# A change to a kernel

A Trainium2 kernel in raw Bass. Each change is traced through the code before it is run; then its result is given, and at the end why.

## The inputs

From the reference program:

~~~python
kernel_name = 'mk_adaln_d1_jaxref_r8_563a82'
_drawn_inputs = setup_inputs
def setup_inputs(seed: int=0):
    np.random.seed(seed)
    _w = jnp.asarray
    def _L0_attn_setup():
        import jax, jax.numpy as jnp
        import numpy as np
        D_HEAD = 64
        MASK_FILL = -1000000.0
        key = jax.random.key(seed)
        ks = jax.random.split(key, 5)
        batch, seq, d_model, n_heads, d_head = (4, 256, 128, 16, D_HEAD)
        bound_qkv = float(np.sqrt(6.0 / (d_model + n_heads * d_head)))
        bound_out = float(np.sqrt(6.0 / (d_head + n_heads * d_model)))
        return {'resid': jax.random.normal(ks[0], (batch, seq, d_model), dtype=jnp.float32), 'W_Q': jax.random.uniform(ks[1], (d_model, n_heads, d_head), jnp.float32, -bound_qkv, bound_qkv), 'W_K': jax.random.uniform(ks[2], (d_model, n_heads, d_head), jnp.float32, -bound_qkv, bound_qkv), 'W_V': jax.random.uniform(ks[3], (d_model, n_heads, d_head), jnp.float32, -bound_qkv, bound_qkv), 'W_out': jax.random.uniform(ks[4], (d_head, n_heads, d_model), jnp.float32, -bound_out, bound_out), 'b_out': jnp.zeros((d_model,), dtype=jnp.float32)}
    _L0_attn_in = _L0_attn_setup()
    def _L0_ffn_setup():
        import jax, jax.numpy as jnp
        import numpy as np
        from jax import lax
        D = 128
        H = 512
        E = 8
        TOPK = 2
        key = jax.random.key(seed)
        ks = jax.random.split(key, 7)
        s = 0.02
        return {'x': jax.random.normal(ks[0], (2, 256, D), dtype=jnp.float32), 'W1': jax.random.normal(ks[1], (E, D, H), dtype=jnp.float32) * s, 'b1': jnp.zeros((E, H), dtype=jnp.float32), 'W2': jax.random.normal(ks[2], (E, H, D), dtype=jnp.float32) * s, 'b2': jnp.zeros((E, D), dtype=jnp.float32), 'Wr': jax.random.normal(ks[3], (D, E), dtype=jnp.float32) * s, 'br': jnp.zeros((E,), dtype=jnp.float32)}
    _L0_ffn_in = _L0_ffn_setup()
    _L0_c = _w((lambda *s: np.random.randn(*s).astype(np.float32) * 0.05)(16, 128))
    _L0_wmod = _w((lambda *s: np.random.randn(*s).astype(np.float32) * 0.05)(128, 6 * 128) * 128 ** (-0.5))
    _d = {'L0_attn_resid': _L0_attn_in['resid'], 'L0_attn_W_Q': _L0_attn_in['W_Q'], 'L0_attn_W_K': _L0_attn_in['W_K'], 'L0_attn_W_V': _L0_attn_in['W_V'], 'L0_attn_W_out': _L0_attn_in['W_out'], 'L0_attn_b_out': _L0_attn_in['b_out'], 'L0_ffn_W1': _L0_ffn_in['W1'], 'L0_ffn_b1': _L0_ffn_in['b1'], 'L0_ffn_W2': _L0_ffn_in['W2'], 'L0_ffn_b2': _L0_ffn_in['b2'], 'L0_ffn_Wr': _L0_ffn_in['Wr'], 'L0_ffn_br': _L0_ffn_in['br'], 'L0_c': _L0_c, 'L0_wmod': _L0_wmod}
    _x0 = _d['L0_attn_resid']
    _d['L0_attn_resid'] = jax.random.normal(jax.random.fold_in(jax.random.key(seed), 1), (16, 512, 128), dtype=_x0.dtype)
    del _x0
    return _d
def setup_inputs(seed=0):
    import zlib
    import numpy as np
    out = dict(_drawn_inputs(seed))
    spreads = {'L0_attn_b_out': (0.0, 0.338),
     'L0_ffn_b1': (0.0, 0.8),
     'L0_ffn_b2': (0.0, 0.487),
     'L0_ffn_br': (0.0, 0.46)}
    factors = {'L0_attn_W_Q': 8.0,
     'L0_attn_W_K': 8.0,
     'L0_attn_W_V': 4.134,
     'L0_attn_W_out': 4.081,
     'L0_ffn_W1': 5.97,
     'L0_ffn_W2': 5.39,
     'L0_ffn_Wr': 3.655}
    for name, (base, spread) in spreads.items():
        noise = np.random.default_rng([zlib.crc32(name.encode()), seed]).standard_normal(out[name].shape)
        drawn = base * np.exp(spread * noise) if base else spread * noise
        out[name] = jnp.asarray(drawn.astype(out[name].dtype))
    for name, factor in factors.items():
        out[name] = (out[name] * factor).astype(out[name].dtype)
    return out
~~~

## The kernel

This version passes the check below. Parts that the changes do not touch are left out, as marked.

~~~python
from contextlib import ExitStack
import concourse.bass as bass
from concourse import mybir
F32 = mybir.dt.float32
F32R = mybir.dt.float32r
ALU = mybir.AluOpType
ACT = mybir.ActivationFunctionType
AX = mybir.AxisListType
ds = bass.ds
P = 128
EPS = 1e-5
NEG = -1e30
# ... lines 13 to 16 left out
ROW_AT = {3: 0, 2: 512, 0: 896, 1: 1024}
ROW_IN_BANK = {3: 0, 2: 0, 0: 384, 1: 0}
# ... lines 19 to 30 left out
AHEAD = [[], [2, 3], [2, 3], [2, 3], [2, 3], [2], [], [2]]
def ahead_before(e):
    return sum(len(AHEAD[i]) for i in range(e))
def adaln_moe_kernel(nc, resid, W_Q, W_K, W_V, W_out, b_out, W1, b1, W2, b2, Wr, br, c_in, wmod, out):
    B, S, D = resid.shape
    NH, DH = W_Q.shape[1], W_Q.shape[2]
    E, _, H = W1.shape
    NT = S // P
    NP = NH // 2
    HC = H // P
    QK = NH * DH
    SCALE = float(DH) ** -0.5
    assert D == P and S == 512 and DH == 64 and NP == 8 and E == 8 and HC == 4 and B >= 4
    with ExitStack() as ctx:
        def sb(name, shape, dt=F32, at=ctx):
            return at.enter_context(nc.sbuf_tensor(name, shape, dt))
        def sem(name):
            return ctx.enter_context(nc.semaphore(name))
# ... lines 49 to 53 left out
        S_BANK = [s_banks[0:2], s_banks[2:4], [spare, g_bank]]
# ... lines 55 to 72 left out
        def pair(per, b, p):
            return per * NP * b + per * p
        def wait_alone(engine, semaphore, count):
            engine.wait_ge(semaphore, count)
            engine.nop(nofuse=True)
# ... lines 78 to 82 left out
        def batches_from_middle(engine, front, rear, middle):
# ... lines 84 to 88 left out
            def onward(b, first, last):
                rear(b, middle, first, last)
                for p in range(middle + 1, NP):
# ... lines 92 to 100 left out
            upto(B - 1, False, True)
            onward(B - 1, False, True)
        def turned(u, first_bank):
            two = banks[:, first_bank:first_bank + 2, :]
            if u < 2:
                return (probs_T[:, u, 0:1024].rearrange("p (j a s) -> p j a s", a=2, s=DH),
                        two.rearrange("p a (j s) -> p j a s", s=DH))
            return (probs_T[:, :, 1024:1280].rearrange("p h (r a s) -> p h r a s", a=2, s=DH),
                    two[:, :, 0:256].rearrange("p a (h r s) -> p h r a s", h=2, s=DH))
        side = banks[:, 4:6, 256:512].rearrange("p a (t s) -> p t a s", s=DH)
        def in_halves(x):
            return x.rearrange("p (t a s) -> p t a s", a=2, s=DH)
        def before(b, p):
            return (b, p - 1) if p > 0 else (b - 1, NP - 1)
        def two_before(b, p):
            return before(*before(b, p))
        def three_before(b, p):
            return before(*two_before(b, p))
        def after(b, p):
            return (b, p + 1) if p < NP - 1 else (b + 1, 0)
        x_in = sem("x_in")
        with ExitStack() as pa:
            def sa(name, shape, dt=F32):
                return sb(name, shape, dt, pa)
            wq = [sa("wq_hi", [P, QK], F32R), sa("wq_lo", [P, QK], F32R)]
            wk = [sa("wk_hi", [P, QK], F32R), sa("wk_lo", [P, QK], F32R)]
# ... lines 127 to 132 stand in the diff
            probs_T = sa("probs_T", [P, 2, HEAD_COLS])
            attn_T = sa("attn_T", [P, S])
            o_part = sa("o_part", [P, S])
            mask_w = sa("mask_w", [P, 512])
            z_hi = sa("z_hi", [P, NP, S], F32R)
            z_lo = sa("z_lo", [P, NP, S], F32R)
            v_sb = sa("v_sb", [P, NT, QK])
            probs = sa("probs", [P, 2, 2, HEAD_COLS])
        with ExitStack() as pb:
            def sbb(name, shape, dt=F32):
                return sb(name, shape, dt, pb)
            assert QK == 2 * H and H == S and H == HC * D and 2 * HEAD_COLS == 5 * H
            w1_hi = sbb("w1_hi", [P, E, H], F32R)
            w1_lo = sbb("w1_lo", [P, E, H], F32R)
            w2_hi = sbb("w2_hi", [P, E, HC, D], F32R)
            w2_lo = sbb("w2_lo", [P, E, HC, D], F32R)
            hidden = sbb("hidden", [P, 2, HC, S])
            hid_lo = sbb("hid_lo", [P, 2, HC, S], F32R)
            hid_hi = sbb("hid_hi", [P, 2, HC, S], F32R)
            w_rows = sbb("w_rows", [P, E, S])
            y_w = sbb("y_w", [P, S])
            acc = sbb("acc", [P, S])
            def sa(name, shape, dt=F32):
                return sb(name, shape, dt, pb)
            h_hi = sa("h_hi", [P, S], F32R)
            h_lo = sa("h_lo", [P, S], F32R)
            bo_col = sa("bo_col", [P, 1])
            neg_max = sa("neg_max", [P, 2, 8])
            denom = sa("denom", [P, 2, 8])
            rdenom = sa("rdenom", [P, 2, 8])
            raw_w = [v_sb[:, i, :] for i in range(3)]
            raw_wo = hidden[:, 1, 2:4, :].rearrange("p c s -> p (c s)")
            zv = probs[:, 1, :, :].rearrange("p b n -> p (b n)")
            wmod_sb = zv[:, 0:6 * D]
            c_rows = zv[0:B, 1024:1024 + D]
            b1_rows = zv[0:E * HC, 1152:1152 + P]
            b2_rows = zv[0:E, 1600:1600 + D]
            c_cols = zv[:, 1280:1280 + B]
            e_c = zv[:, 1312:1312 + B]
            e1_c = zv[:, 1344:1344 + B]
            sig_c = zv[:, 1376:1376 + B]
            silu_c = zv[:, 1408:1408 + B]
            g_sign = [hidden[:, 1, 1, 0:B], hidden[:, 1, 1, 32:32 + B]]
            g_mag = [hidden[:, 1, 1, 64:64 + B], hidden[:, 1, 1, 96:96 + B]]
            flat_w = [tuple(w[:, :] for w in pair_w) for pair_w in (wq, wk, wv)]
            flat_w.append(tuple(w[:, :, :].rearrange("p n d -> p (n d)") for w in wo))
            w_raw = sa("w_raw", [P, E, H])
            logits = sa("logits", [P, NT, E])
            logits_T = sa("logits_T", [P, P])
            top = sa("top", [P, NT, E])
            chosen = sa("chosen", [P, NT, E])
            shifted = sa("shifted", [P, NT, E])
            expd = sa("expd", [P, NT, E])
            kept = sa("kept", [P, NT, E])
            w_now = sa("w_now", [P, NT, E])
            w_sum = sa("w_sum", [P, NT])
            w_rsum = sa("w_rsum", [P, NT])
            w_T = sa("w_T", [NT * E, P])
            w_kept = nc.dram_tensor("w_kept", [B, E, S], F32)
            acc_gated = sa("acc_gated", [P, S])
            y_result = sa("y_result", [P, NT, D])
# ... lines 194 to 238 left out
            exp_c = sem("exp_c")
            dve_chain = sem("dve_chain")
            c_ok = sem("c_ok")
            silu_ok = sem("silu_ok")
            mod_ok = sem("mod_ok")
            mod_ps = sem("mod_ps")
            gates_ok = sem("gates_ok")
            b_ok = sem("b_ok")
            w_split = sem("w_split")
            first_rounded = sem("first_rounded")
            first_split = sem("first_split")
            qk_ps = sem("qk_ps")
            s_ps = sem("s_ps")
            t_ps = sem("t_ps")
            z_ps = sem("z_ps")
            v_ps = sem("v_ps")
            lnT_ps = sem("lnT_ps")
            o_ps = sem("o_ps")
            oT_ps = sem("oT_ps")
            q_hi = sem("q_hi")
            k_hi = sem("k_hi")
            t_act = sem("t_act")
            p_exp = sem("p_exp")
            v_done = sem("v_done")
            h_full = sem("h_full")
            h_rounded = sem("h_rounded")
# ... lines 265 to 270 stand in the diff
            rden = sem("rden")
            z_done = sem("z_done")
            ln_stat = sem("ln_stat")
            ln_mv = sem("ln_mv")
            ln_xn = sem("ln_xn")
            h_rest = sem("h_rest")
            o_gated = sem("o_gated")
            x_mid = sem("x_mid")
            p_norm = sem("p_norm")
            ln_eps = sem("ln_eps")
            ln_rstd = sem("ln_rstd")
            with nc.Block() as block:
                @block.sync
                def _(sp):
                    def body(b, first, last):
                        if not last:
                            sp.wait_ge(x_in, 16 * b + 16)
                            sp.dma_start(x_all[:, ds((b + 1) * NT, NT), :],
                                         resid[ds(b + 1, 1)].rearrange("b (t p) d -> p (b t) d", p=P))\
                                .then_inc(x_in, 16)
                    sp.dma_start(c_rows, c_in).then_inc(load_c, 16)
                    sp.dma_start(x_all[:, 0:NT, :], resid[0].rearrange("(t p) d -> p t d", p=P)).then_inc(x_in, 16)
                    sp.dma_start(wmod_sb, wmod).then_inc(load_mod, 16)
                    for i, src in enumerate((W_Q, W_K)):
                        sp.dma_start(raw_w[i][:, 0:P], src.rearrange("d h c -> d (h c)")[:, 0:P]).then_inc(load_first[i], 16)
                    sp.dma_start(b1_rows, b1.rearrange("e (c p) -> (e c) p", p=P)).then_inc(load_b, 16)
# ... lines 297 to 338 left out
                def _(pool):
                    def inv_std(b):
                        wait_alone(pool, ln_mv, NT * b + NT)
                        pool.tensor_scalar(var_eps[:, :], meanvar[:, :, 1], EPS, 1.0, ALU.add, ALU.mult)\
# ... lines 343 to 357 left out
                    for half in range(2):
                        pool.dma_start(raw_wo[half * DH:(half + 1) * DH, :].rearrange("p (n d) -> p n d", n=NP),
                                       wo_v[half]).then_inc(load_w[3], 16)
                    pool.dma_start(bo_col[:, :], b_out.rearrange("(d o) -> d o", o=1)).then_inc(load_kept, 16)
                    pool.dma_start(br_b[:, :], br.partition_broadcast(P)).then_inc(load_kept, 16)
                    pool.dma_start(wr_sb[:, :], Wr).then_inc(load_kept, 16)
                    pool.wait_ge(load_kept, 48)
                    def router_inv_std(b):
                        wait_alone(pool, r_mv, NT * b + NT)
                        pool.tensor_scalar(var_eps[:, :], meanvar[:, :, 1], EPS, 1.0, ALU.add, ALU.mult).then_inc(r_eps, 1)
                        pool.wait_ge(r_eps, b + 1)
                        pool.tensor_tensor(rstd[:, :], var_eps[:, :], neg_half[:, :], ALU.pow).then_inc(r_rstd, 1)
                    def summed(b, e):
                        return (E - 1) * b + e
                    def add_expert(b, e):
                        wait_alone(pool, y_weighted, expert(b, e) + 1)
                        if e > 1:
                            wait_alone(pool, y_summed, summed(b, e - 1))
                        pool.tensor_tensor(acc[:, :], acc[:, :], y_w[:, :], ALU.add).then_inc(y_summed, 1)
                    def body(b, first, last):
                        for p in range(NP):
                            if p == 2 and not last:
                                inv_std(b + 1)
                            if p == 2 and last:
                                router_inv_std(0)
                            wait_alone(pool, rden, pair(1, b, p) + 1)
                            for h in range(2):
                                for r in ROW_ORDER:
                                    at, n = ROW_AT[r], (r + 1) * P
                                    part = probs[:, p % 2, h, at:at + n]
# ... lines 388 to 393 stand in the diff
                            add_expert(b - 1, E - 1)
                        if not last:
                            router_inv_std(b + 1)
                        if first:
                            pool.wait_ge(oT_ps, B)
                        for e in range(1, E - 2 if last else E - 1):
                            add_expert(b, e)
                    batches(pool, experts)
                @block.tensor
                def _(pe):
                    def split_product(ps, a, b):
                        pe.matmul(ps, a[0], b[0], start=True, stop=False)
                        pe.matmul(ps, a[1], b[0], start=False, stop=False)
                        return pe.matmul(ps, a[0], b[1], start=False, stop=True)
                    h_cols = (h_hi[:, :], h_lo[:, :])
                    def project_q(b, p):
                        pe.wait_ge(h_rest, b + 1)
                        if not isinstance(b, int) or b > 0 or p > 0:
                            pe.wait_ge(q_lo, pair(1, b, p))
                        cols = slice(p * P, (p + 1) * P)
                        split_product(q_bank, (wq[0][:, cols], wq[1][:, cols]), h_cols).then_inc(qk_ps, 1)
                    def project_k(b, p):
                        if not isinstance(b, int) or b > 0 or p > 0:
                            pe.wait_ge(k_lo, pair(1, b, p))
                        cols = slice(p * P, (p + 1) * P)
                        split_product(k_bank, (wk[0][:, cols], wk[1][:, cols]), h_cols).then_inc(qk_ps, 1)
                    def turn_beside(tiles):
                        for t, tile in enumerate(tiles):
                            for half in range(2):
                                own = slice(half * DH, (half + 1) * DH)
                                mm = pe.transpose(side[:, t, half, :], tile[own, :], ident[own, own])
                        return mm
# ... lines 426 to 431 stand in the diff
                            pe.wait_ge(k_lo, pair(1, b, p) + 1)
                        if young and not begin:
                            pe.wait_ge(s_masked, (2, 6, 8)[u])
# ... lines 435 to 440 stand in the diff
                            for q, k, start, stop in ((q_hi2, k_hi2, True, False), (q_lo2, k_hi2, False, False),
                                                      (q_hi2, k_lo2, False, True)):
                                for h in range(2):
                                    own = slice(h * DH, (h + 1) * DH)
                                    mm = pe.matmul(S_BANK[u][h][:, at:at + n], q[own, p % 2, rows],
                                                   k[own, p % 2, 0:n], start=start, stop=stop)
                        mm.then_inc(s_ps, 1)
                    T_HEAD = [(0, r) for r in range(4)] + [(1, r) for r in range(1, 4)] + [(3, 3)]
                    T_UNITS = [[(h, c, r, j * DH) for j, (c, r) in enumerate(T_HEAD)] for h in range(2)]
                    T_UNITS.append([(h, 2, r, (2 * h + r - 2) * DH) for h in range(2) for r in (2, 3)])
                    def transposes(b, p, u, first_bank):
                        for h, c, r, at in T_UNITS[u]:
                            src = ROW_AT[r] + c * P
                            for half in range(2):
                                own = slice(half * DH, (half + 1) * DH)
                                mm = pe.transpose(banks[:, first_bank + half, at:at + DH],
                                                  probs[own, p % 2, h, src:src + P], ident[own, own])
                        mm.then_inc(t_ps, 1)
                    def weigh_values(b, p, bank=z_bank):
                        pe.wait_ge(t_dve, pair(2, b, p) + 2)
                        pe.wait_ge(t_act, pair(1, b, p) + 1)
                        pe.wait_ge(v_done, 8 * b + 4 + 4 * (p // 4))
                        for c in range(NT):
                            for h in range(2):
                                n = S - c * P
                                hc = (2 * p + h) * DH
                                mm = pe.matmul(bank[h * DH:(h + 1) * DH, c * P:S], v_sb[:, c, hc:hc + DH],
                                               probs_T[:, h, KEY_AT[c]:KEY_AT[c] + n], start=(c == 0), stop=(c == NT - 1))
                        mm.then_inc(z_ps, 1)
                    def values(b, p, n, i):
# ... lines 471 to 473 left out
                        pe.wait_ge(s_masked, pair(8, b, p) + (7, 2)[n])
                        toks, cols = slice(t * P, (t + 1) * P), slice(half * 512, half * 512 + 512)
                        split_product(V_BANK[n], (h_hi[:, toks], h_lo[:, toks]),
                                      (wv[0][:, cols], wv[1][:, cols])).then_inc(v_ps, 1)
                    def project_out(b, half, masked, part=range(4), bank=o_bank):
                        pe.wait_ge(z_done, pair(1, b, 4 * half + 4))
                        pe.wait_ge(s_masked, masked)
                        for i in part:
                            p, begin, end = 4 * half + i, i == 0, i == 3
                            pe.matmul(bank, wo[0][:, p, :], z_hi[:, p, :], start=begin, stop=False)
# ... lines 484 to 522 left out
                    def first_chunk(b, e, c, begin):
                        if not begin:
                            pe.wait_ge(hid, HC * expert(b, e - 1) + c + 1)
                        cols = slice(c * P, (c + 1) * P)
# ... lines 527 to 535 left out
                    def second_layer(b, e, young):
                        y_bank = y_banks[e % 2]
                        if not young:
                            pe.wait_ge(y_weighted, expert(b, e) - 1)
                        for c in range(HC):
                            pe.wait_ge(hid_lo_ok, HC * expert(b, e) + c + 1)
                            hi, lo = hid_hi[:, e % 2, c, :], hid_lo[:, e % 2, c, :]
                            pe.matmul(y_bank, w2_hi[:, e, c, :], hi, start=(c == 0), stop=False)
                            pe.matmul(y_bank, w2_lo[:, e, c, :], hi, start=False, stop=False)
                            mm = pe.matmul(y_bank, w2_hi[:, e, c, :], lo, start=False, stop=(c == HC - 1))
                        mm.then_inc(y_ps, 1)
                    def sum_T(b):
                        pe.wait_ge(y_gated, b + 1)
                        for t in range(NT):
                            mm = pe.transpose(out_bank[:, t * P:(t + 1) * P], acc_gated[:, t * P:(t + 1) * P],
                                              ident[:, :])
                        mm.then_inc(out_ps, 1)
                    def body(b, first, last):
                        for p in range(NP):
                            begin, young = first and p == 0, first and p < 2
                            has_next = not (last and p == NP - 1)
                            prev, prev2, nxt = before(b, p), two_before(b, p), after(b, p)
                            done = pair(8, b, p)
                            now = chunks(p, first, last)
                            put = chunk_banks(p, first, last)
                            if p > 0 and 1 in chunk_banks(p - 1, first, last):
                                pe.wait_ge(v_done, 8 * b + chunks(p - 1, first, last)[-1] + 1)
                            if p == 0 and not first:
                                pe.wait_ge(v_done, 8 * b + 1)
                            if p == 3 and not first:
# ... lines 566 to 578 stand in the diff
                            scores(b, p, 2, begin, young)
                            if not young:
                                weigh_values(*prev2)
                            if begin:
                                pe.wait_ge(w_split, 1)
                            if has_next:
                                project_q(*nxt)
                            if begin:
                                pe.wait_ge(w_split, 2)
                            if has_next:
                                pe.wait_ge(s_masked, done + 1)
                                project_k(*nxt)
                            if first and p == 1:
                                pe.wait_ge(w_split, 3)
                            if first and p == 6:
                                pe.wait_ge(w_split, 4)
                            for n, i in enumerate(now):
                                if n > 1:
                                    pe.wait_ge(v_done, 8 * b + now[n - 2] + 1)
                                values(b, p, put[n], i)
                            if p == 2 and not first:
                                project_out(b - 1, 1, done + 2)
                            if p == 6 and not last:
                                project_out(b, 0, done + 2)
                            if p == 7 and last:
                                pe.wait_ge(s_masked, done + 1)
                                router_logits(0, k_bank)
                                project_out(b, 0, done + 2, range(2))
                            if not begin:
                                pe.wait_ge(s_masked, done + 6)
# ... lines 609 to 614 left out
                                wait_alone(pe, p_norm, pair(8, *prev) + 8)
# ... lines 616 to 618 left out
                                wait_alone(pe, s_masked, done + 8)
                                transposes(*prev, 0, T_PAIR[0])
                                if not young:
                                    pe.wait_ge(z_done, pair(1, *prev))
                                if has_next:
                                    pe.wait_ge(q_lo, pair(1, *nxt) + 1)
# ... lines 625 to 664 left out
                    project_out(end, 0, pair(8, end, NP), range(2, 4))
                    weigh_values(end, NP - 2, banks[:, 4, :])
# ... lines 667 to 672 left out
                    wait_alone(pe, p_norm, pair(8, end, NP))
                    transposes(end, NP - 1, 2, T_PAIR_END[2])
                    wait_alone(pe, hid, 2)
                    transposes(end, NP - 1, 0, T_PAIR_END[0])
                    wait_alone(pe, z_done, pair(1, end, NP - 1))
                    transposes(end, NP - 1, 1, T_PAIR_END[1])
                    pe.wait_ge(o_half, B)
                    first_chunk(0, 0, 3, True)
                    weigh_values(end, NP - 1, banks[:, 6, :])
# ... lines 682 to 685 left out
                    project_out(end, 1, pair(8, end, NP), bank=s_banks[3])
# ... lines 687 to 725 left out
                    for half in range(2):
                        cols = slice(half * 2 * P, (half + 1) * 2 * P)
# ... lines 728 to 743 left out
                def _(act):
# ... lines 745 to 750 left out
                    def round_q(b, p, reused):
                        act.wait_ge(qk_ps, pair(2, b, p) + 1)
                        if reused:
                            act.wait_ge(s_ps, pair(3, b, p) - 3)
                        act.activation(q_hi2[:, p % 2, :], q_bank, ACT.Copy).then_inc(q_hi, 1)
                    def round_k(b, p):
                        act.wait_ge(qk_ps, pair(2, b, p) + 2)
                        act.activation(k_hi2[:, p % 2, :], k_bank, ACT.Copy).then_inc(k_hi, 1)
                    def evac_T(b, p, begin, first_bank=T_PAIR[1]):
                        act.wait_ge(t_ps, pair(3, b, p) + T_PLACE[1])
                        if not begin:
                            act.wait_ge(z_ps, pair(1, b, p))
                        act.activation(*turned(1, first_bank), ACT.Copy).then_inc(t_act, 1)
                    def exponentials(b, p, h, u, rows=None):
                        for i, r in enumerate(UNITS[u]):
                            if rows is not None and r not in rows:
                                continue
                            at, n, col = ROW_AT[r], (r + 1) * P, 4 * h + r
                            act.wait_ge(s_masked, pair(8, b, p) + masked_at(h, u) + i + 1)
                            part = probs[:, p % 2, h, at:at + n]
                            act.activation(part, part, ACT.Exp, bias=neg_max[:, p % 2, col:col + 1], scale=-1.0,
                                           accum_out=denom[:, p % 2, col:col + 1]).then_inc(p_exp, 1)
                    def round_h(b):
                        act.wait_ge(h_full, b + 1)
                        if not isinstance(b, int) or b > 0:
                            act.wait_ge(qk_ps, pair(2, b, 0))
                        act.activation(h_hi[:, :], hf[:, :], ACT.Copy).then_inc(h_rounded, 1)
                    def round_z(b, p, bank=z_bank):
                        act.wait_ge(z_ps, pair(1, b, p) + 1)
# ... lines 780 to 786 left out
                    def values_out(b, n, i):
                        cols = slice((i // 4) % 2 * 512, (i // 4) % 2 * 512 + 512)
                        act.wait_ge(v_ps, 8 * b + i + 1)
                        act.activation(v_sb[:, i % 4, cols], V_BANK[n], ACT.Copy).then_inc(v_done, 1)
                    def round_weights(i):
                        (hi, lo), raw, load = flat_w[i], (raw_w + [raw_wo])[i], load_w[i]
                        begin = P if i < 2 else 0
                        act.wait_ge(load, 32 if i == 3 else 16)
                        act.activation(hi[:, begin:QK], raw[:, begin:QK], ACT.Copy).then_inc(w_rounded, 1)
# ... lines 796 to 825 left out
                    def router_round_h(b):
# ... lines 827 to 829 left out
                        else:
                            act.wait_ge(qk_ps, 2 * NP * B)
# ... lines 832 to 846 left out
                    def hidden_chunk(b, e, c, young):
                        act.wait_ge(hid_ps, HC * expert(b, e) + c + 1)
                        if not young:
# ... lines 850 to 852 left out
                    def round_chunk(b, e, c, young):
                        act.wait_ge(hid, HC * expert(b, e) + c + 1)
                        if not young:
                            act.wait_ge(y_ps, expert(b, e - 1))
                        act.activation(hid_hi[:, e % 2, c, :], hidden[:, e % 2, c, :], ACT.Copy).then_inc(hid_hi_act, 1)
                    def round_ahead(b, e, c, young):
                        act.wait_ge(hid, HC * expert(b, e) + c + 1)
                        if not young:
                            act.wait_ge(y_ps, expert(b, e - 1))
                        act.activation(hid_hi[:, e % 2, c, :], hidden[:, e % 2, c, :], ACT.Copy).then_inc(hid_hi_ahead, 1)
                    def front(b, p, first, last):
                        begin = first and p == 0
                        has_next = not (last and p == NP - 1)
                        prev, nxt = before(b, p), after(b, p)
                        now = chunks(p, first, last)
                        exponentials(b, p, 0, 0)
                        exponentials(b, p, 1, 0)
                        if begin:
                            round_q(*nxt, False)
                            round_k(*nxt)
                        exponentials(b, p, 0, 1)
                        exponentials(b, p, 1, 1, [2])
                        if not (first and p < 2):
                            round_z(*two_before(b, p))
                        if has_next and not begin:
                            round_q(*nxt, True)
                        exponentials(b, p, 1, 1, [0])
                        if has_next and not begin:
                            round_k(*nxt)
                        if not has_next:
                            round_w(1, 0)
                            round_w(1, 1)
                        put = chunk_banks(p, first, last)
                        if now:
                            values_out(b, put[0], now[0])
                        exponentials(b, p, 0, 2)
                    def rear(b, p, first, last):
                        begin = first and p == 0
                        prev = before(b, p)
                        now = chunks(p, first, last)
# ... lines 893 to 898 stand in the diff
                        if p == 5 and last:
                            act.wait_ge(t_dve, pair(2, *prev) + 1)
                            router_h_evac(0, in_halves(hf[:, :]), side)
                        if p == 6 and not last:
                            round_h(b + 1)
# ... lines 904 to 910 stand in the diff
                            round_weights(3)
                    batches_from_middle(act, front, rear, 2)
                    for e in range(2, 4):
                        round_w(1, e)
                    half_out(B - 1)
                    for e in range(4, 6):
                        round_w(1, e)
                    round_z(B - 1, NP - 2, banks[:, 4, :])
                    logit_exp(0)
                    hidden_chunk(0, 0, 0, True)
                    hidden_chunk(0, 0, 1, True)
                    round_w(1, 6)
                    evac_T(B - 1, NP - 1, False, T_PAIR_END[1])
                    hidden_chunk(0, 0, 2, True)
                    round_w(1, 7)
                    round_z(B - 1, NP - 1, banks[:, 6, :])
                    weights_out(0, s_banks[2])
                    round_chunk(0, 0, 0, True)
                    round_chunk(0, 0, 1, True)
                    hidden_chunk(0, 0, 3, True)
                    round_w(2, 0)
                    act.wait_ge(o_ps, 2 * B)
                    def experts(b, first, last):
                        for e in range(E):
                            young = first and e < 2
                            if first and e == 0:
                                continue
                            if first:
                                round_w(2, e)
                            hidden_chunk(b, e, 0, young)
# ... lines 941 to 944 left out
                            hidden_chunk(b, e, 1, young)
                            if e == 7 and first:
                                router_round_h(b + 1)
                            round_chunk(b, e, 0, young)
                            hidden_chunk(b, e, 2, young)
                            if e == 7 and not first and not last:
                                router_round_h(b + 1)
                            round_chunk(b, e, 1, young)
                            hidden_chunk(b, e, 3, young)
# ... lines 954 to 959 left out
                            if first:
                                for c in AHEAD[e]:
                                    round_ahead(b, e, c, young)
# ... lines 963 to 972 left out
                def _(dve):
# ... lines 974 to 992 left out
                    def rest_q(b, p):
                        dve.wait_ge(q_hi, pair(1, b, p) + 1)
                        dve.tensor_tensor(q_lo2[:, p % 2, :], q_bank, q_hi2[:, p % 2, :].bitcast(F32),
                                          ALU.subtract).then_inc(q_lo, 1)
                    def rest_k(b, p):
                        dve.wait_ge(k_hi, pair(1, b, p) + 1)
                        dve.tensor_tensor(k_lo2[:, p % 2, :], k_bank, k_hi2[:, p % 2, :].bitcast(F32),
                                          ALU.subtract).then_inc(k_lo, 1)
                    def evac_T(b, p, u, begin, first_bank):
                        dve.wait_ge(t_ps, pair(3, b, p) + T_PLACE[u])
                        if not begin:
                            dve.wait_ge(z_ps, pair(1, b, p))
                        dve.tensor_copy(*turned(u, first_bank)).then_inc(t_dve, 1)
                    def mask_and_max(b, p, h, u):
                        wait_alone(dve, s_ps, pair(3, b, p) + u + 1)
                        for r in UNITS[u]:
                            at, n, col = ROW_AT[r], (r + 1) * P, ROW_IN_BANK[r]
                            dve.tensor_tensor_reduce(out=probs[:, p % 2, h, at:at + n],
                                                     in0=S_BANK[u][h][:, col:col + n],
                                                     in1=mask_w[:, 512 - n:512], scale=-SCALE, scalar=BIG,
                                                     op0=ALU.add, op1=ALU.min,
                                                     accum_out=neg_max[:, p % 2, 4 * h + r:4 * h + r + 1])\
                                .then_inc(s_masked, 1)
                    def invert_sums(b, p):
                        dve.wait_ge(p_exp, pair(8, b, p) + 8)
                        dve.reciprocal(rdenom[:, p % 2, :], denom[:, p % 2, :]).then_inc(rden, 1)
                    def rest_z(b, p, bank=z_bank):
                        dve.wait_ge(z_rounded, pair(1, b, p) + 1)
                        dve.tensor_tensor(z_lo[:, p, :], bank, z_hi[:, p, :].bitcast(F32), ALU.subtract)\
                            .then_inc(z_done, 1)
                    def gate_attention(b, bank=o_bank):
# ... lines 1024 to 1027 left out
                        dve.scalar_tensor_tensor(out=attn_T[:, :], in0=bank, scalar=gate_cols[:, 0, ds(b, 1)],
                                                 in1=o_part[:, :], op0=ALU.mult, op1=ALU.add).then_inc(o_gated, 1)
                    def add_attention(b, bank=None):
                        dve.wait_ge(oT_ps, b + 1)
                        xs = x_all[:, ds(b * NT, NT), :]
                        if bank is None:
                            xs, turned_o = xs.rearrange("p t (a s) -> p t a s", s=DH), side
                        else:
                            turned_o = bank.rearrange("p (t d) -> p t d", t=NT)
                        dve.tensor_tensor(xs, turned_o, xs, ALU.add).then_inc(x_mid, 1)
# ... lines 1038 to 1046 left out
                    def split_weights(i):
                        (hi, lo), raw = flat_w[i], (raw_w + [raw_wo])[i]
                        begin = P if i < 2 else 0
                        dve.wait_ge(w_rounded, i + 1)
                        dve.tensor_tensor(lo[:, begin:QK], raw[:, begin:QK], hi[:, begin:QK].bitcast(F32), ALU.subtract)\
# ... lines 1052 to 1071 left out
                    link(dve.tensor_scalar(e1_c, e_c, 1.0, None, ALU.add))
# ... lines 1073 to 1078 left out
                    dve.tensor_scalar(mod_cols[:, 1, :], mod_cols[:, 1, :], 1.0, None, ALU.add).then_inc(mod_ok, 1)
# ... lines 1080 to 1084 left out
                    link(dve.tensor_scalar(mod_cols[:, 4, :], mod_cols[:, 4, :], 1.0, None, ALU.add))
# ... lines 1086 to 1119 left out
                    def choose(b, bank=logit_bank):
                        dve.wait_ge(r_logit_ps, b + 1)
                        router_link(b, dve.tensor_tensor(logits[:, :, :], bank,
                                                  br_b[:, :].unsqueeze(1).broadcast_to([P, NT, E]), ALU.add))
# ... lines 1124 to 1129 left out
                    def weights(b):
                        dve.wait_ge(r_exp, b + 1)
                        router_link(b, dve.tensor_tensor(kept[:, :, :], expd[:, :, :], chosen[:, :, :], ALU.mult))
                        router_link(b, dve.tensor_reduce(w_sum[:, :], kept[:, :, :], AX.X, ALU.add))
# ... lines 1134 to 1141 left out
                    def rest_chunk(b, e, c, young):
# ... lines 1143 to 1148 left out
                        else:
                            own_before = 2 * expert(b, e) - ahead_before(e if in_first else E)
                            own = [i for i in (2, 3) if not (in_first and i in AHEAD[e])].index(c) + 1
                            dve.wait_ge(hid, HC * expert(b, e) + c + 1)
                            if not young:
                                dve.wait_ge(y_ps, expert(b, e - 1))
                            dve.tensor_copy(hi, full).then_inc(hid_hi_dve, 1)
                            dve.wait_ge(hid_hi_dve, own_before + own)
                        dve.tensor_tensor(hid_lo[:, e % 2, c, :], full, hi.bitcast(F32), ALU.subtract)\
                            .then_inc(hid_lo_ok, 1)
                    def weigh_expert(b, e, begin):
                        dve.wait_ge(y_ps, expert(b, e) + 1)
                        dve.wait_ge(w_laid[e], 16 * (b + 1))
                        if e == 0 and not begin:
# ... lines 1163 to 1165 left out
                        dve.scalar_tensor_tensor(out=acc[:, :] if e == 0 else y_w[:, :], in0=y_banks[e % 2],
                                                 scalar=b2_cols[:, e:e + 1], in1=w_rows[:, e, :],
                                                 op0=ALU.add, op1=ALU.mult).then_inc(y_weighted, 1)
                    def finish(b, begin):
                        dve.wait_ge(out_ps, b + 1)
                        if not begin:
                            dve.wait_ge(stored, 16 * b)
                        dve.tensor_tensor(y_result[:, :, :], out_bank.rearrange("p (t d) -> p t d", t=NT),
                                          x_all[:, ds(b * NT, NT), :], ALU.add).then_inc(y_out, 1)
                    def front(b, p, first, last):
                        begin, nxt = first and p == 0, after(b, p)
                        if not begin:
# ... lines 1178 to 1181 left out
                        if begin:
# ... lines 1183 to 1187 left out
                    def rear(b, p, first, last):
                        begin, early = first and p == 0, first and p < 2
                        prev, nxt = before(b, p), after(b, p)
                        has_next = not (last and p == NP - 1)
# ... lines 1192 to 1201 left out
                        if has_next and not begin:
# ... lines 1203 to 1219 left out
                        if not begin:
# ... lines 1221 to 1223 left out
                        if not begin:
# ... lines 1225 to 1227 left out
                    invert_sums(end, NP - 1)
                    choose(0, k_bank[:, 0:NT * E].rearrange("p (t e) -> p t e", t=NT))
                    split_expert(1, 2)
                    rest_z(end, NP - 2, banks[:, 4, :])
                    split_expert(1, 3)
                    evac_T(end, NP - 1, 2, False, T_PAIR_END[2])
                    evac_T(end, NP - 1, 0, False, T_PAIR_END[0])
# ... lines 1235 to 1237 left out
                    rest_z(end, NP - 1, banks[:, 6, :])
# ... lines 1239 to 1243 left out
                    def experts(b, first, last):
                        for e in range(E):
                            young = first and e < 2
# ... lines 1247 to 1250 left out
                            for c in range(HC):
# ... lines 1252 to 1255 left out
                                if not (first and e == 0):
                                    rest_chunk(b, e, c, young)
# ... lines 1258 to 1274 left out
                    dve.scalar_tensor_tensor(out=acc_gated[:, :], in0=y_w[:, :], scalar=gate_cols[:, 1, B - 1:B],
                                             in1=acc_gated[:, :], op0=ALU.mult, op1=ALU.add).then_inc(half_gated, 1)
                    dve.wait_ge(w_laid[E - 1], 16 * B)
                    dve.wait_ge(half_gated, 1)
                    for half in range(2):
                        cols = slice(half * 2 * P, (half + 1) * 2 * P)
                        dve.wait_ge(y_ps, expert(B - 1, E - 1) + half + 1)
                        dve.scalar_tensor_tensor(out=acc[:, cols], in0=Y_LAST[half],
                                                 scalar=b2_cols[:, E - 1:E], in1=w_rows[:, E - 1, cols],
                                                 op0=ALU.add, op1=ALU.mult).then_inc(half_weighed, 1)
                        dve.wait_ge(half_weighed, half + 1)
                        dve.scalar_tensor_tensor(out=acc_gated[:, cols], in0=acc[:, cols], scalar=gate_cols[:, 1, B - 1:B],
                                                 in1=acc_gated[:, cols], op0=ALU.mult, op1=ALU.add).then_inc(half_gated, 1)
                    dve.wait_ge(stored, 16 * (B - 1))
                    for half in range(2):
                        dve.wait_ge(out_ps, B + half)
                        dve.tensor_tensor(y_result[:, 2 * half:2 * half + 2, :],
                                          banks[:, 6 + half, 0:2 * P].rearrange("p (t d) -> p t d", t=2),
                                          x_all[:, (B - 1) * NT + 2 * half:(B - 1) * NT + 2 * half + 2, :], ALU.add)\
# ... lines 1294 to 1307 left out
    shape = inputs["L0_attn_resid"].shape
# ... lines 1309 to 1312 left out
~~~

## The check

Each version is built for the chip and then run in the instruction-level simulator with its race detector on. The run must end, and the outputs must be finite and agree with the reference within bounds. A version can fail by a data race, a semaphore race, a deadlock, NaN or inf, wrong values, a read of memory that it has not written, or a refusal by the build. The simulator fills memory that was never written with NaN and refuses most reads of bytes that still belong to an earlier tile.

## Change 1, to the kernel above

~~~diff
--- before.py
+++ after.py
@@ -127,6 +127,8 @@
             wv = [sa("wv_hi", [P, QK], F32R), sa("wv_lo", [P, QK], F32R)]
             q_hi2 = sa("q_hi2", [P, 2, S], F32R)
             q_lo2 = sa("q_lo2", [P, 2, S], F32R)
+            q_full = sa("q_full", [P, 2, P])
+            k_full = sa("k_full", [P, 2, P])
             k_hi2 = sa("k_hi2", [P, 2, S], F32R)
             k_lo2 = sa("k_lo2", [P, 2, S], F32R)
             wo = [sa("wo_hi", [P, NP, D], F32R), sa("wo_lo", [P, NP, D], F32R)]
@@ -265,6 +267,7 @@
             o_half = sem("o_half")
             z_rounded = sem("z_rounded")
             q_lo = sem("q_lo")
+            q_whole, k_whole = sem("q_whole"), sem("k_whole")
             k_lo = sem("k_lo")
             t_dve = sem("t_dve")
             s_masked = sem("s_masked")
@@ -388,6 +391,17 @@
                                     pool.tensor_scalar(part, part, rdenom[:, p % 2, 4 * h + r:4 * h + r + 1], 1.0,
                                                        ALU.mult, ALU.mult)\
                                         .then_inc(p_norm, 1)
+                            if not (last and p >= NP - 2):
+                                join(*after(*after(b, p)))
+                    def join(b, p):
+                        wait_alone(pool, q_lo, pair(1, b, p) + 1)
+                        pool.tensor_tensor(q_full[:, p % 2, :], q_hi2[:, p % 2, 0:P].bitcast(F32),
+                                           q_lo2[:, p % 2, 0:P].bitcast(F32), ALU.add).then_inc(q_whole, 1)
+                        wait_alone(pool, k_lo, pair(1, b, p) + 1)
+                        pool.tensor_tensor(k_full[:, p % 2, :], k_hi2[:, p % 2, 0:P].bitcast(F32),
+                                           k_lo2[:, p % 2, 0:P].bitcast(F32), ALU.add).then_inc(k_whole, 1)
+                    join(0, 0)
+                    join(0, 1)
                     batches(pool, body)
                     def experts(b, first, last):
                         if not first:
@@ -426,6 +440,18 @@
                     def h_transposes(b):
                         wait_alone(pe, ln_xn, NT * b + NT)
                         turn_beside([xn[:, t, :] for t in range(NT)]).then_inc(lnT_ps, 1)
+                    def first_rows(b, p, begin, young):
+                        pe.wait_ge(q_whole, pair(1, b, p) + 1)
+                        pe.wait_ge(k_whole, pair(1, b, p) + 1)
+                        if young and not begin:
+                            pe.wait_ge(s_masked, 6)
+                        if not young:
+                            pe.wait_ge(t_dve, pair(2, b, p) - 3)
+                        at = ROW_IN_BANK[0]
+                        for h in range(2):
+                            own = slice(h * DH, (h + 1) * DH)
+                            pe.matmul(S_BANK[1][h][:, at:at + P], q_full[own, p % 2, :], k_full[own, p % 2, :],
+                                      start=True, stop=True)
                     def scores(b, p, u, begin, young):
                         if u == 0:
                             pe.wait_ge(q_lo, pair(1, b, p) + 1)
@@ -435,6 +461,8 @@
                         if not young and u > 0:
                             pe.wait_ge(t_dve, pair(2, b, p) - (3, 2)[u - 1])
                         for r in UNITS[u]:
+                            if r == 0:
+                                continue
                             n = (r + 1) * P
                             at = ROW_IN_BANK[r]
                             rows = slice(r * P, (r + 1) * P)
@@ -566,13 +594,14 @@
                                 pe.wait_ge(o_gated, b)
                             if p == 7 and not last:
                                 pe.wait_ge(o_half, b + 1)
-                            scores(b, p, 0, begin, young)
                             if p == 5 and not first:
                                 pe.wait_ge(x_mid, b)
                             if p == 6 and not last:
                                 pe.wait_ge(h_full, b + 2)
                             if p == 6 and last:
                                 pe.wait_ge(r_full, 1)
+                            first_rows(b, p, begin, young)
+                            scores(b, p, 0, begin, young)
                             scores(b, p, 1, begin, young)
                             if begin:
                                 pe.wait_ge(b_ok, 1)
@@ -893,6 +922,7 @@
                         put = chunk_banks(p, first, last)
                         for n, i in zip(put[1:], now[1:]):
                             values_out(b, n, i)
+                        exponentials(b, p, 1, 2)
                         if p == 5 and not last:
                             act.wait_ge(t_dve, pair(2, *prev) + 1)
                             h_evac(b + 1, in_halves(hf[:, :]), side)
@@ -904,7 +934,6 @@
                             half_out(b)
                         if p == 6 and last:
                             router_round_h(0)
-                        exponentials(b, p, 1, 2)
                         if not begin:
                             evac_T(*prev, first and p == 1)
                         if begin:
~~~

### Trace

1. The hunks in order.
 - Allocation: `q_full`, `k_full`, each [P, 2, P] F32, enter the `pa` stack between `q_lo2` and `k_hi2`.
 - Semaphores: `q_whole`, `k_whole`.
 - Pool: `join` reads `q_hi2`/`q_lo2`/`k_hi2`/`k_lo2` columns 0:128. It is called for (0,0) and (0,1) up front, then two pairs ahead at the end of each body trip.
 - PE: `first_rows` makes row 0 of `S_BANK[1]`, columns 384:512, with one fp32 matmul per head.
 - PE: `scores` skips r == 0.
 - PE: the `x_mid`, `h_full` and `r_full` waits move ahead of `first_rows` and `scores(b, p, 0)`.
 - ACT: `exponentials(b, p, 1, 2)` moves ahead of the p == 5 and p == 6 work in `rear`.

2. The new sums. `tensor_tensor` on Pool reads SBUF only and writes SBUF, so the engine is legal. `wait_alone(pool, q_lo, pair(1, b, p) + 1)` covers `q_lo2` for that pair. `rest_q` itself waits `q_hi`, so `q_hi2` is covered too; K is the same. For the first pair, the calls `join(0, 0)` and `join(0, 1)` supply slots 0 and 1 before any body trip. Every pair is joined once: trip P joins P+2, and `if not (last and p >= NP - 2)` stops the last two. The counts reach pair+1 as `first_rows` expects.

3. Can `join(P+2)` overwrite a `q_full` slot that `first_rows(P)` still reads? It needs `q_lo` for P+2, which follows `q_hi`, then `qk_ps` of `project_q(P+2)`. PE issues that in trip P+1, after `first_rows(P)`. The Trainium skill states that matmuls start and complete in program order on the tensor engine, so the slot is free. K follows the same chain.

4. Can ACT overwrite `q_hi2` slot p%2 while Pool reads it? `round_q` for pair N waits `s_ps` at 3N-3, meaning pair N-2 is fully scored. Those scores stand behind `pe.wait_ge(q_whole, ...)` and `pe.wait_ge(k_whole, ...)` for N-2. The join has finished by then.

5. Row 0 in PSUM. Row 0 sits at 384 and row 2 at 0:384 of the same bank. `first_rows` writes row 0 complete with `start=True, stop=True`. Row 2's later start clears only the written bits of the bank, never data, and row 0 takes no further matmul. The `s_ps` increment for unit 1 is on row 2's last matmul, which completes after row 0. The two heads are different row tiles but go to `S_BANK[1][0]` and `S_BANK[1][1]`, two banks. No fault in this step.

6. Bank reuse. For the second pair, `pe.wait_ge(s_masked, 6)` is the same number as `(2, 6, 8)[1]`. For later pairs, `pair(2, b, p) - 3` is the same number as `- (3, 2)[0]`. The wait on pairs 5 and 6 for `side` (`x_mid`, `h_full`, `r_full`) now precedes the early write. These cover the old guards of unit 1.

7. Does an earlier wait or a Pool wait close a cycle? `join(P+2)` needs `project_q`/`project_k` of P+2 in PE trip P+1. Those need masks and older transposes: `weigh_values` of P-1, whose normalisation Pool did before. `invert_sums(P+1)` feeds only Pool's next trip. At p == 2, `inv_std(b + 1)` now stands behind `join` of pair 3. Whether DVE waits for that result before `rest_k` of pair 3 lies in left-out lines of `rear`, so this stays undecided. The ACT move depends on `s_masked` of its own pair, which PE has already scored, so no printed cycle follows.

8. Now the place of the new buffers. `with ExitStack() as pa:` ends before `with ExitStack() as pb:` begins, yet `wq`, `v_sb`, `probs` are used afterwards. So `pb` is laid over the freed `pa` space. The assertion `QK == 2 * H and H == S and H == HC * D and 2 * HEAD_COLS == 5 * H` gives HEAD_COLS = 1280 and ties the layouts. How do the element counts per partition compare?

9. Old `pa`, in fp32 elements:
 - wq and wk: 4096.
 - wv, q_hi2 and q_lo2: 4096.
 - k_hi2, k_lo2 and wo: 4096.
 - probs_T 2560, attn_T 512, o_part 512, mask_w 512: 4096.
 - z_hi, z_lo and v_sb: 4096 each.
 - probs: 2*2*1280 = 5120.

 The sum is 7*4096 + 5120 = 33792. `pb` up to `acc` is w1_hi, w1_lo, w2_hi, w2_lo, hidden, hid_lo, hid_hi, w_rows at 4096 each, then y_w and acc at 512: 8*4096 + 1024 = 33792. The two ends match exactly, and `h_hi = sa("h_hi", [P, S], F32R)` comes next, from the second `sa`, which allocates in `pb`. It occupies 33792 to 34304.

10. The new buffers add 2*128 + 2*128 = 512 elements inside `pa`. `probs` therefore moves from 28672–33792 to 29184–34304. Its last 512 elements, `probs[:, 1, 1, 768:1280]`, now lie exactly on `h_hi[:, 0:512]`. `h_hi` is not an expert-phase buffer: `h_cols = (h_hi[:, :], h_lo[:, :])` feeds `project_q` and `project_k`, and `values` reads `h_hi` and `h_lo` too, throughout attention.

11. Which accesses meet? In the first odd pair, (0,1), slot p%2 = 1, `mask_and_max(0, 1, 1, 1)` writes row 2 at 512:896, whose part 768:896 is `h_hi[:, 0:128]`, and row 0 at 896:1024, which is `h_hi[:, 128:256]`. Unit 2 writes row 1 at 1024:1280, which is `h_hi[:, 256:512]`. The only PE guard in that function is `wait_alone(dve, s_ps, pair(3, b, p) + u + 1)`, that is 5 for unit 1 and 6 for unit 2.

12. In the same trip PE passes `scores(b, p, 2)` and then runs `project_q(*nxt)` for pair 2, streaming all of `h_hi`. Its waits are `h_rest` and `q_lo` at 2. The mask of unit 1 may start once `s_ps` is 5, before or during this read, and nothing makes it wait for `qk_ps` of pair 2. `project_k` waits only `s_masked` at 8+1, the first mask, so later masks are unordered with it as well. Could `round_h` refill `h_hi`? It runs once per batch, at p == 6, so no refill protects these reads. The values would also be wrong: h is replaced by masked scores, exponentials and normalised probabilities.

13. The other shifted overlaps, briefly. `zv` uses at most column 1728 of 2560 in probs slot 1, below the 2048 where `h_hi` begins. `raw_wo` falls on z_hi chunks 5 and 6 instead of 6 and 7, still early in use. The expert-phase overlaps also move by 512, but come much later. SBUF peak does not grow, since `pb` extends far beyond 34304.

14. Forecast. The synchronisation of the new sums and of row 0 holds as printed. The fault is the 2 KiB shift of `probs` onto the live `h_hi`. It is met in pair 1 of the first batch, as unordered DVE writes against PE reads of the same bytes, so a race report is expected ahead of the corrupted output. An unseen cycle around `inv_std` is only a lesser possibility.

Verdict before the run: it fails with a data race (chance of passing: 4 in 100).

### Result

The version failed with a data race.

~~~text
RaceCondition: Single-core race (core 0)
WRITE(probs) without proper synchronization with prior op READ(h_hi) which is PE instruction #85, but this WRITE is only synchronized with PE instructions through #77.
Prior Instruction I-975 :  PE Matmult out=[dt.float32@banks_set+512:[[4096, 128], [1, 512]]] in=[dt.float32r@h_hi_set:[[512, 128], [1, 512]], dt.float32r@wq_lo_set+256:[[1024, 128], [1, 128]]] start_tensor_calc=False stop_tensor_calc=False tile_size=(128, 128) tile_position=(0, 0) 
Current Instruction I-6616 : DVE TENSOR_TENSOR_REDUCE_ADD_MIN out=[dt.float32@probs_set+4352:[[5120, 128], [1, 384]], dt.float32@neg_max_set+14:[[16, 128], [1, 1]]] in=[dt.float32@banks_set+2560:[[4096, 128], [1, 384]], dt.float32@mask_w_set+128:[[512, 128], [1, 384]], 300000000000000000000000000000000000000, -0.125] isa_opcode=174 verify=True op_name=TENSOR_TENSOR_REDUCE_ADD_MIN rd1_en=True subdim=0 shape=CustomDveShape.TTSS imm2=0.0 row=1 perf_max=0 stateful=False 
~~~

## Trying a fix

Steps 10 to 12 found it. The write at probs_set+4352 is row 2 of slot 1, head 1; its last 128 elements are h_hi's first 128. PE #85 reads h_hi with wq_lo, while DVE is ordered only through #77. The pa length must return, so y_result hosts both sums.

~~~diff
--- before.py
+++ after.py
@@ -128,6 +128,4 @@
             q_hi2 = sa("q_hi2", [P, 2, S], F32R)
             q_lo2 = sa("q_lo2", [P, 2, S], F32R)
-            q_full = sa("q_full", [P, 2, P])
-            k_full = sa("k_full", [P, 2, P])
             k_hi2 = sa("k_hi2", [P, 2, S], F32R)
             k_lo2 = sa("k_lo2", [P, 2, S], F32R)
@@ -194,4 +192,6 @@
             acc_gated = sa("acc_gated", [P, S])
             y_result = sa("y_result", [P, NT, D])
+            q_full = y_result[:, 0:2, :]
+            k_full = y_result[:, 2:4, :]
             y_banks = [banks[:, 4, :], banks[:, 5, :]]
             Y_LAST = [banks[:, 5, 0:2 * P], banks[:, 0, 0:2 * P]]
~~~

Without the 512 elements, probs again ends at 33792, where h_hi begins. The views add no space, and finish writes y_result only after out_ps, which PE raises after every first_rows, itself behind q_whole and k_whole. An unprinted attention use of y_result would break this. A larger risk is a hidden cycle: the earlier x_mid wait, or inv_std behind join, could deadlock on left-out DVE lines. The repair of this race itself looks sound. Chance of passing: 72 in 100.

The patched version passed the check.

The pass confirms that moving the sums out of `pa` removes the race and exposes no second fault there; the patched version was not run on a chip. It cures the fault, with no order added and the change kept. It gives up own bytes: the sums must be dead before `finish` writes `y_result`. "The pa length must return" is too strong: 512 elements of padding in `pb` between `w1_lo` and `w2_hi`, where the sums stood in `pa`, would also keep every later pair of offsets as it was, if they fit in SBUF (not run). Padding just before `h_hi` would separate only `probs` from `h_hi` and leave the other shifted overlaps.

## Why change 1 failed

The deciding rule is in the code: the two stacks share addresses, so buffers with different names need order wherever their bytes overlap. Before the change no semaphore protected these lines; the matched length of 33792 elements did, since `probs` ended where `h_hi` began. A chip would be harmed (not run): the engines run unsynchronized by the Trainium skill's overview, and even an ordered write would replace `h_hi` values that later `project_k` and `values` read.

The trace in hindsight. Steps 8 to 12 decided it, and their sums recount. In step 12, "waits only `s_masked` at 8+1" is too narrow: `project_k` also waits `k_lo` at 2. The scores of pair 1 already wait for that count, so it does not order the later masks and the finding stands. In step 10, "not an expert-phase buffer" goes beyond the print, since the body of `router_round_h` is left out; the finding does not need it. Step 7 left the `inv_std` cycle undecided on left-out lines; the patched version keeps that Pool order and ran to the end, so the doubt closes for the simulator. It also keeps the waits that steps 2 to 6 examine, and no fault showed in them there. Step 13 is too quick where it says that the expert-phase overlaps "come much later". With the shift, `z_lo[:, 7, :]` and `hid_hi[:, 0, 0, :]` both lie at 24576 to 25088. ACT runs `round_chunk(0, 0, 0, True)` soon after `round_z(B - 1, NP - 1, banks[:, 6, :])`, and no printed wait orders it with the write of `z_lo` in `rest_z(end, NP - 1, banks[:, 6, :])`. On the printed lines that is a second race from the same shift, which the run did not reach; the patch removes it too, because it restores every offset.

To carry over. When a buffer is added to a stack whose space a second stack reuses by matched sizes, recompute the offsets of everything allocated after it and check which live buffer of the other stack each now covers.
